# A change to a kernel

A Trainium2 kernel in Tile for eight cores. Each change is traced through the code before it is run; then its result is given, and at the end why.

## The inputs

From the reference program:

~~~python
kernel_name = 'mk_decoder_postln_d1_seqx_r4_0be323'
~~~

The reference program's inputs, by name, type and shape, before any split over the cores:

~~~text
x: bfloat16 [16, 256, 256]
ctx_1024: bfloat16 [16, 256, 256]
L0_attn_A: bfloat16 [256]
L0_attn_B: bfloat16 [256, 256]
L0_attn_W: bfloat16 [256, 256]
L0_attn_b: bfloat16 [256]
L0_xattn_Wq: bfloat16 [256, 256]
L0_xattn_bq: bfloat16 [256]
L0_xattn_Wk: bfloat16 [256, 256]
L0_xattn_bk: bfloat16 [256]
L0_xattn_Wv: bfloat16 [256, 256]
L0_xattn_bv: bfloat16 [256]
L0_xattn_Wo: bfloat16 [256, 256]
L0_xattn_bo: bfloat16 [256]
L0_ffn_router_w1: bfloat16 [256, 128]
L0_ffn_router_w2: bfloat16 [128, 16]
L0_ffn_w1: bfloat16 [16, 256, 512]
L0_ffn_w2: bfloat16 [16, 256, 512]
L0_ffn_w3: bfloat16 [16, 512, 256]
~~~

## The kernel

This version passes the check below.

~~~python
import numpy as np
import ml_dtypes
from contextlib import ExitStack
import concourse.bass as bass
from concourse import mybir
F32 = mybir.dt.float32
BF16 = mybir.dt.bfloat16
I32 = mybir.dt.int32
ACT = mybir.ActivationFunctionType
ALU = mybir.AluOpType
PSUM = bass.MemoryType.PSUM
WIN = 50
QW = 178
NPM = 5
def input_shard_spec():
    ax = ("core_a", "core_b", "hbm")
    return {"x": (ax, None, None), "ctx_1024": (ax, None, None)}
def _consts():
    pos = np.arange(256, dtype=np.float64)
    inv = 1.0 / 10000.0 ** (np.arange(0, 16, 2) / 16.0)
    fr = pos[None, :] * np.concatenate([inv, inv])[:, None]
    sgn = np.where(np.arange(16) < 8, -1.0, 1.0)[:, None]
    cos, sin = np.cos(fr), np.sin(fr) * sgn
    tabq = np.tile(np.concatenate([cos, sin], 0) / 4.0, (4, 1))
    tabkc = np.tile(cos, (8, 1))
    tabks = np.tile(sin, (8, 1))
    k = np.arange(128)[:, None]
    q = np.arange(QW)[None, :]
    m0 = (np.abs(q - k) <= WIN).astype(np.float64)
    m1 = (np.abs((q + 78) - (k + 128)) <= WIN).astype(np.float64)
    ex = np.zeros((128, 2, 128))
    for hf in range(2):
        for j in range(4):
            for i in range(32):
                ex[(hf * 4 + j) * 16 + i % 16, hf, j * 32 + i] = 1
    iota = np.tile(np.arange(256)[None, :], (128, 1))
    parts = [np.eye(128), tabq, tabkc, tabks, m0, m1, ex.reshape(128, 256), iota]
    return np.concatenate(parts, 1).astype(ml_dtypes.bfloat16)
def kernel(tc, ins, outs):
    nc = tc.nc
    PE, DVE, SC, GP = nc.tensor, nc.vector, nc.scalar, nc.gpsimd
    out = outs[0]
    cb_np = _consts()
    NCB = cb_np.shape[1]
    cb = nc.inline_tensor(cb_np, name="cb")
    cf_np = np.zeros((128, 130), np.float32)
    cf_np[:, :128] = np.eye(128)
    cf_np[:, 128] = np.arange(128)
    cf_np[:, 129] = np.arange(128) + 128
    cf = nc.inline_tensor(cf_np, name="cf")
    ti = nc.inline_tensor(np.tile(np.arange(256, dtype=np.int32)[None, :], (16, 1)), name="ti")
    with ExitStack() as st:
        cp = st.enter_context(tc.tile_pool(name="cp", bufs=1))
        wp = st.enter_context(tc.tile_pool(name="wp", bufs=1))
        rp = st.enter_context(tc.tile_pool(name="rp", bufs=2))
        psA = st.enter_context(tc.tile_pool(name="psA", bufs=2, space=PSUM))
        psB = st.enter_context(tc.tile_pool(name="psB", bufs=2, space=PSUM))
        psC = st.enter_context(tc.tile_pool(name="psC", bufs=1, space=PSUM))
        def pA2():
            return psA.tile([128, 1024], F32, tag="A", name="psA2")
        half = []
        def pA(dt=F32):
            if not half:
                t = pA2()
                half.extend([t[:, 512:1024], t[:, 0:512]])
            v = half.pop()
            return v if dt == F32 else v.bitcast(BF16)
        def pB(dt=F32):
            t = psB.tile([128, 512], F32, tag="B", name="psB1")
            return t[:]
        cd = psC.tile([128, 1024], F32, name="cd")
        def pD(dt=F32):
            v = cd[:, 512:1024]
            return v if dt == F32 else v.bitcast(BF16)
        cbt = cp.tile([128, NCB], BF16, name="cbt")
        def shared(tag, nm, kb=4):
            return cp.tile([128, kb * 512], BF16, tag=tag, name=nm)
        s5 = shared("S5", "xcn")
        xn = s5[:, 0:1024].rearrange("p (a b) -> p a b", a=4)
        cn = s5[:, 1024:2048].rearrange("p (a b) -> p a b", a=4)
        wn = {}
        s1 = shared("S1", "wn1")
        s3 = shared("S3", "wn2")
        s2 = shared("S2", "wtr")
        s4 = shared("S4", "xcT")
        s6 = shared("S6", "vaug")
        s7 = shared("S7", "kqcat", 8)
        def part(t, i, a=2):
            return t[:, i * 512:(i + 1) * 512].rearrange("p (a b) -> p a b", a=a)
        for i, n in enumerate(("L0_attn_B", "L0_attn_W", "L0_xattn_Wq", "L0_xattn_Wk")):
            wn[n] = part(s1, i)
        for i, n in enumerate(("L0_xattn_Wv", "L0_xattn_Wo")):
            wn[n] = part(s3, i)
        rows = cp.tile([1, 6, 256], BF16, name="rows")
        cft = cp.tile([128, 130], F32, name="cft")
        tit = cp.tile([16, 256], I32, name="tit")
        rw1 = cp.tile([128, 2, 128], BF16, name="rw1")
        rw2 = cp.tile([128, 16], BF16, name="rw2")
        def wload(eng, n):
            eng.dma_start(out=wn[n], in_=ins[n][:, :].rearrange("(j p) f -> p j f", p=128))
        def xload(b):
            nc.sync.dma_start(out=xn[:, 2 * b:2 * b + 2, :], in_=ins["x"][b].rearrange("(h p) d -> p h d", p=128))
        xload(0)
        nc.scalar.dma_start(out=cbt[:, 0:128], in_=cb[:, 0:128])
        wload(nc.sync, "L0_attn_B")
        nc.scalar.dma_start(out=cn, in_=ins["ctx_1024"][:, :, :].rearrange("b (h p) d -> p (b h) d", p=128))
        for i, n in enumerate(("L0_attn_A", "L0_xattn_bk", "L0_attn_b", "L0_xattn_bq", "L0_xattn_bv", "L0_xattn_bo")):
            nc.gpsimd.dma_start(out=rows[0:1, i, :], in_=ins[n][:].rearrange("(o d) -> o d", o=1))
        wload(nc.sync, "L0_attn_W")
        xload(1)
        wload(nc.scalar, "L0_xattn_Wk")
        wload(nc.sync, "L0_xattn_Wq")
        nc.scalar.dma_start(out=cbt[:, 128:], in_=cb[:, 128:])
        wload(nc.sync, "L0_xattn_Wv")
        nc.sync.dma_start(out=cft[:], in_=cf[:, :])
        wload(nc.sync, "L0_xattn_Wo")
        nc.sync.dma_start(out=rw1[:], in_=ins["L0_ffn_router_w1"][:, :].rearrange("(j p) f -> p j f", p=128))
        nc.sync.dma_start(out=rw2[:], in_=ins["L0_ffn_router_w2"][:, :])
        nc.sync.dma_start(out=tit[:], in_=ti[:, :])
        wg = []
        for g in range(4):
            wt = wp.tile([128, 12288], BF16, name=f"wt{g}")
            v = (wt[:, 0:4096].rearrange("p (e j f) -> p e j f", e=4, j=2),
                 wt[:, 4096:8192].rearrange("p (e j f) -> p e j f", e=4, j=2),
                 wt[:, 8192:12288].rearrange("p (e j f) -> p e j f", e=4, j=4))
            wg.append(v)
            for t, n in zip(v, ("L0_ffn_w1", "L0_ffn_w2", "L0_ffn_w3")):
                nc.sync.dma_start(out=t, in_=ins[n][g * 4:(g + 1) * 4].rearrange("e (j p) f -> p e j f", p=128))
        o = 128
        ident = cbt[:, 0:128]
        tabq = cbt[:, o:o + 256]; o += 256
        tabkc = cbt[:, o:o + 256]; o += 256
        tabks = cbt[:, o:o + 256]; o += 256
        mask = cbt[:, o:o + 2 * QW]; o += 2 * QW
        expand = cbt[:, o:o + 256]; o += 256
        iota = cbt[:, o:o + 256]
        identf = cft[:, 0:128]
        ones = cp.tile([1, 256], BF16, name="ones")
        DVE.memset(ones[:], 1.0)
        mhalf = cp.tile([128, 2], F32, name="mhalf")
        DVE.memset(mhalf[:], -0.5)
        vaug = s6[:].rearrange("p (a h i) -> p a h i", a=4, i=32)
        GP.memset(s6[:], 1.0)
        rw1f = None
        rw2f = cp.tile([128, 16], F32, name="rw2f")
        pms = []
        for i in range(NPM):
            pm = cp.tile([128, 1336], BF16, name=f"pm{i}")
            pms.append(pm)
        xT = s4[:, 0:1024].rearrange("p (a b) -> p a b", a=2)
        cT = s4[:, 1024:2048].rearrange("p (a b) -> p a b", a=2)
        def tr_act(src, dst, b, cpy):
            p = pA(BF16)
            for d in range(2):
                for t in range(2):
                    PE.transpose(p[:, d * 256 + t * 128:d * 256 + (t + 1) * 128], src[:, b * 2 + t, d * 128:(d + 1) * 128], ident)
            cpy(dst[:, :, b * 256:(b + 1) * 256], p[:, 0:512].rearrange("p (d t) -> p d t", d=2))
        def tr_w(n):
            p = pA(BF16)
            for k in range(2):
                for j in range(2):
                    PE.transpose(p[:, k * 256 + j * 128:k * 256 + (j + 1) * 128], wn[n][:, j, k * 128:(k + 1) * 128], ident)
            return p[:, 0:512]
        flat = lambda t: t.rearrange("p a b -> p (a b)")
        tr_act(xn, xT, 0, DVE.tensor_copy)
        BT = part(s2, 0)
        WT = part(s2, 1)
        SC.copy(flat(BT), tr_w("L0_attn_B"))
        cols = cp.tile([128, 10], F32, name="cols")
        bperm = cp.tile([1, 16, 32], BF16, name="bperm")
        bks = cp.tile([1, 16, 16], BF16, name="bks")
        pcol = pD()
        PE.matmul(pcol[:, 0:1], rows[:, 0, 0:128], ones[0:1, 0:1], start=True, stop=True)
        PE.matmul(pcol[:, 1:2], rows[:, 0, 128:256], ones[0:1, 0:1], start=True, stop=True)
        DVE.tensor_copy(cols[:, 0:2], pcol[:, 0:2])
        SC.copy(flat(WT), tr_w("L0_attn_W"))
        hT = cp.tile([128, 2, 512], BF16, name="hT")
        def ssm(b):
            cs = slice(b * 256, (b + 1) * 256)
            pu = pB()
            for n in range(2):
                for k in range(2):
                    PE.matmul(pu[:, n * 256:(n + 1) * 256], BT[:, k, n * 128:(n + 1) * 128], xT[:, k, cs], start=(k == 0), stop=(k == 1))
            for n in range(2):
                DVE.tensor_tensor_scan(hT[:, n, cs], cols[:, n:n + 1].broadcast_to([128, 256]),
                                       pu[:, n * 256:(n + 1) * 256], 0.0, ALU.mult, ALU.add)
        def rstd_of(mv, nm):
            ve = rp.tile([128, 2], F32, name="ve" + nm, tag="ve")
            r = rp.tile([128, 2], F32, name="rstd" + nm, tag="rstd")
            GP.tensor_scalar(ve[:], mv[:, :, 1], 1e-5, None, ALU.add)
            GP.tensor_tensor(r[:], ve[:], mhalf[:], ALU.pow)
            return r
        x1t = cp.tile([128, 1024], F32, tag="S8", name="x1")
        x1 = x1t[:].rearrange("p (a b) -> p a b", a=4)
        x1T = cp.tile([128, 2, 512], BF16, name="x1T")
        def ln1(b):
            mv = rp.tile([128, 2, 2], F32, name="mv1", tag="mv")
            py = pB()
            for h in range(2):
                t = 2 * b + h
                pys = py[:, h * 256:(h + 1) * 256]
                PE.matmul(pys, ones[0:1, 0:128], rows[0:1, 2, :], start=(h == 0), stop=False, skip_group_check=True)
                PE.matmul(pys, ident, xn[:, t, :], start=False, stop=False, skip_group_check=True)
            for n in range(2):
                for h in range(2):
                    t = 2 * b + h
                    PE.matmul(py[:, h * 256:(h + 1) * 256], hT[:, n, t * 128:(t + 1) * 128], WT[:, n, :], start=False, stop=(n == 1), skip_group_check=True)
            for h in range(2):
                bs = rp.tile([128, 6], F32, name="bs", tag="bs", bufs=4)
                DVE.bn_stats(bs[:], py[:, h * 256:(h + 1) * 256])
                DVE.bn_aggr(mv[:, h, :], bs[:])
            r = rstd_of(mv, "1")
            for h in range(2):
                DVE.tensor_scalar(x1[:, 2 * b + h, :], py[:, h * 256:(h + 1) * 256], mv[:, h, 0:1], r[:, h:h + 1], ALU.subtract, ALU.mult)
            pt = pB()
            for h in range(2):
                for d in range(2):
                    PE.transpose(pt[:, d * 256 + h * 128:d * 256 + (h + 1) * 128], x1[:, 2 * b + h, d * 128:(d + 1) * 128], identf)
            SC.copy(x1T[:, :, b * 256:(b + 1) * 256], pt.rearrange("p (d t) -> p d t", d=2))
        wkA = s2[:, 1024:1536].rearrange("p (k h i) -> p k h i", k=2, i=16)
        wkB = s2[:, 1536:2048].rearrange("p (k h i) -> p k h i", k=2, i=16)
        wq = cp.tile([128, 2, 16, 32], BF16, name="wq")
        wvT = part(s3, 2)
        woT = part(s3, 3)
        kr = cp.tile([128, 2, 512], BF16, name="kr")
        kcat = s7[:, 0:2048].rearrange("p (a b) -> p a b", a=4)
        qcat = s7[:, 2048:4096].rearrange("p (a b) -> p a b", a=4)
        def prep_k():
            hv = lambda i: rows[:, i, :].rearrange("o (h i) -> o h i", i=16)
            GP.tensor_copy(bks[:, :, 0:8], hv(1)[:, :, 8:16])
            GP.tensor_copy(bks[:, :, 8:16], hv(1)[:, :, 0:8])
            GP.tensor_copy(bperm[:, :, 0:16], hv(3))
            GP.tensor_copy(bperm[:, :, 16:24], hv(3)[:, :, 8:16])
            GP.tensor_copy(bperm[:, :, 24:32], hv(3)[:, :, 0:8])
            srcs = [bperm[:].rearrange("o h i -> o (h i)")[:, g * 128:(g + 1) * 128] for g in range(4)]
            srcs += [rows[:, 1, 0:128], rows[:, 1, 128:256]]
            srcs += [bks[:].rearrange("o h i -> o (h i)")[:, g * 128:(g + 1) * 128] for g in range(2)]
            pc = pD()
            for i, s in enumerate(srcs):
                PE.matmul(pc[:, i:i + 1], s, ones[0:1, 0:1], start=True, stop=True)
            SC.copy(cols[:, 2:10], pc[:, 0:8])
            pv = tr_w("L0_xattn_Wk").rearrange("p (k h i) -> p k h i", k=2, i=16)
            SC.copy(wkA, pv)
            SC.copy(wkB[:, :, :, 0:8], pv[:, :, :, 8:16])
            SC.copy(wkB[:, :, :, 8:16], pv[:, :, :, 0:8])
        def prep_q():
            pv = tr_w("L0_xattn_Wq").rearrange("p (k h i) -> p k h i", k=2, i=16)
            SC.copy(wq[:, :, :, 0:16], pv)
            SC.copy(wq[:, :, :, 16:24], pv[:, :, :, 8:16])
            SC.copy(wq[:, :, :, 24:32], pv[:, :, :, 0:8])
        def kproj(b):
            cs = slice(b * 256, (b + 1) * 256)
            for m in range(2):
                p = pA()
                for i, wk in enumerate((wkA, wkB)):
                    for k in range(2):
                        PE.matmul(p[:, i * 256:(i + 1) * 256], wk[:, k].rearrange("p h i -> p (h i)")[:, m * 128:(m + 1) * 128], cT[:, k, cs], start=(k == 0), stop=(k == 1))
                t1 = rp.tile([128, 256], BF16, name="t1", tag="t1")
                t2 = rp.tile([128, 256], BF16, name="t2", tag="t2")
                DVE.scalar_tensor_tensor(t1[:], p[:, 0:256], cols[:, 6 + m:7 + m], tabkc, ALU.add, ALU.mult)
                DVE.scalar_tensor_tensor(t2[:], p[:, 256:512], cols[:, 8 + m:9 + m], tabks, ALU.add, ALU.mult)
                DVE.tensor_tensor(kr[:, m, cs], t1[:], t2[:], ALU.add)
            for gg in range(2):
                p = pA()
                for i in range(2):
                    PE.matmul(p[:, i * 256:(i + 1) * 256], expand[:, i * 128:(i + 1) * 128], kr[:, gg, cs], start=True, stop=True)
                SC.copy(kcat[:, gg * 2:gg * 2 + 2, cs], p.rearrange("p (g t) -> p g t", g=2))
        def vproj(b):
            p = pA()
            for h in range(2):
                t = 2 * b + h
                ps = p[:, h * 256:(h + 1) * 256]
                for k in range(2):
                    PE.matmul(ps, cT[:, k, t * 128:(t + 1) * 128], wvT[:, k, :], start=(k == 0), stop=False)
                PE.matmul(ps, ones[0:1, 0:128], rows[0:1, 4, :], start=False, stop=True)
            for h in range(2):
                SC.copy(vaug[:, 2 * b + h, :, 0:16], p[:, h * 256:(h + 1) * 256].rearrange("p (h i) -> p h i", i=16))
        def qproj(b):
            cs = slice(b * 256, (b + 1) * 256)
            for gg in range(2):
                p = pB()
                for i in range(2):
                    g = gg * 2 + i
                    for k in range(2):
                        PE.matmul(p[:, i * 256:(i + 1) * 256], wq[:, k, g * 4:(g + 1) * 4, :].rearrange("p h i -> p (h i)"), x1T[:, k, cs], start=(k == 0), stop=(k == 1))
                for i in range(2):
                    g = gg * 2 + i
                    DVE.scalar_tensor_tensor(qcat[:, g, cs], p[:, i * 256:(i + 1) * 256], cols[:, 2 + g:3 + g], tabq, ALU.add, ALU.mult)
        attnT = cp.tile([128, 2, 512], BF16, name="attnT")
        pmi = [0]
        def attn(b):
            c = b * 256
            pvs = [pB(), pB()]
            blk = lambda t, w: t.rearrange("p (k w) -> p k w", w=w)[:, :, 0:QW]
            def scores(i):
                sc = cd[:] if i % 3 == 2 else pA2()[:]
                for kt in range(2):
                    for u in range(2):
                        j = (i % 2) * 2 + u
                        r = slice(32 * j, 32 * j + 32)
                        PE.matmul(sc[:, u * 512 + kt * 256:u * 512 + kt * 256 + QW], kcat[r, i // 2, c + kt * 128:c + (kt + 1) * 128],
                                  qcat[r, i // 2, c + 78 * kt:c + 78 * kt + QW], start=True, stop=True)
                return sc
            def softm(sc):
                pm = pms[pmi[0] % NPM]
                pmi[0] += 1
                v = blk(pm[:], 334)
                SC.activation(v, blk(sc, 256), ACT.Exp)
                m = mask.rearrange("p (o k w) -> p o k w", o=1, k=2).broadcast_to([128, 2, 2, QW])
                v4 = v.rearrange("p (u k) w -> p u k w", u=2)
                DVE.tensor_tensor(v4, v4, m, ALU.mult)
                return pm
            def pv(i, pm):
                for u in range(2):
                    h = i * 2 + u
                    for qt in range(2):
                        for kt in range(2):
                            o_ = u * 668 + kt * 256 + qt * 128
                            PE.matmul(pvs[qt][:, h * 32:h * 32 + 17], pm[:, o_:o_ + 128],
                                      vaug[:, b * 2 + kt, h, 0:17], start=(kt == 0), stop=(kt == 1))
            pl = []
            for i in range(8):
                pl.append(softm(scores(i)))
                if i >= 2:
                    pv(i - 2, pl[i - 2])
            pv(6, pl[6])
            pv(7, pl[7])
            p = pD(BF16)
            for qt in range(2):
                rec = rp.tile([128, 16], F32, name="rec", tag="rec")
                at = rp.tile([128, 256], BF16, name="at", tag="at")
                v = pvs[qt].rearrange("p (h w) -> p h w", w=32)
                DVE.reciprocal(rec[:], v[:, :, 16])
                DVE.tensor_tensor(at[:].rearrange("p (h w) -> p h w", w=16), v[:, :, 0:16],
                                  rec[:].rearrange("p (h o) -> p h o", o=1).broadcast_to([128, 16, 16]), ALU.mult)
                for d in range(2):
                    PE.transpose(p[:, d * 256 + qt * 128:d * 256 + (qt + 1) * 128], at[:, d * 128:(d + 1) * 128], ident)
            SC.copy(attnT[:, :, c:c + 256], p[:, 0:512].rearrange("p (d t) -> p d t", d=2))
        x2 = cp.tile([128, 4, 256], F32, name="x2")
        x2b = cp.tile([128, 4, 256], BF16, name="x2b")
        def post(b):
            x2p = rp.tile([128, 2, 256], F32, name="x2p", tag="x2p")
            mv = rp.tile([128, 2, 2], F32, name="mv2", tag="mv")
            p = pD()
            for h in range(2):
                t = 2 * b + h
                ps = p[:, h * 256:(h + 1) * 256]
                for d in range(2):
                    PE.matmul(ps, attnT[:, d, t * 128:(t + 1) * 128], woT[:, d, :], start=(d == 0), stop=False)
                PE.matmul(ps, ones[0:1, 0:128], rows[0:1, 5, :], start=False, stop=True)
            for h in range(2):
                t = 2 * b + h
                DVE.tensor_tensor(x2p[:, h, :], p[:, h * 256:(h + 1) * 256], x1[:, t, :], ALU.add)
                bs = rp.tile([128, 6], F32, name="bs", tag="bs", bufs=4)
                DVE.bn_stats(bs[:], x2p[:, h, :])
                DVE.bn_aggr(mv[:, h, :], bs[:])
            r = rstd_of(mv, "2")
            for h in range(2):
                t = 2 * b + h
                DVE.tensor_scalar(x2[:, t, :], x2p[:, h, :], mv[:, h, 0:1], r[:, h:h + 1], ALU.subtract, ALU.mult)
                GP.tensor_copy(x2b[:, t, :], x2[:, t, :])
            pt = pD()
            for h in range(2):
                for d in range(2):
                    PE.transpose(pt[:, d * 256 + h * 128:d * 256 + (h + 1) * 128], x2[:, 2 * b + h, d * 128:(d + 1) * 128], identf)
            hi = rp.tile([128, 512], BF16, name="hi", tag="hi")
            lo = rp.tile([128, 512], BF16, name="lo", tag="lo")
            SC.copy(hi[:], pt)
            DVE.tensor_tensor(lo[:], pt, hi[:], ALU.subtract)
            return hi, lo
        def router(b, hi, lo):
            ph = pD()
            for i, t in enumerate((hi, lo)):
                for k in range(2):
                    PE.matmul(ph[:, 0:256], rw1[:, k, :], t[:, k * 256:(k + 1) * 256], start=(i == 0 and k == 0), stop=(i == 1 and k == 1))
            th = rp.tile([128, 256], F32, name="th", tag="th")
            sh = rp.tile([128, 256], F32, name="sh", tag="sh")
            SC.activation(th[:], ph[:, 0:256], ACT.Tanh, scale=0.5)
            DVE.scalar_tensor_tensor(sh[:], th[:], 1.0, ph[:, 0:256], ALU.add, ALU.mult)
            pl = pD()
            PE.matmul(pl[0:16, 0:256], rw2f[:], sh[:], start=True, stop=True)
            lv = rp.tile([16, 320], F32, name="lv", tag="lv")
            lw = rp.tile([16, 256], F32, name="lw", tag="lw")
            DVE.scalar_tensor_tensor(lv[:, 0:256].bitcast(I32), pl[0:16, 0:256].bitcast(I32), -256, tit[:], ALU.bitwise_and, ALU.bitwise_or)
            nm = rp.tile([16, 1], F32, name="nm", tag="nm")
            cur = lv[:, 0:256]
            for r in range(8):
                v = lv[:, 256 + 8 * r:264 + 8 * r]
                DVE.max(v, cur)
                if r == 0:
                    GP.tensor_scalar(nm[:], lv[:, 256:257], -1.0, None, ALU.mult)
                if r < 7:
                    DVE.match_replace(lw[:], v, cur, -3.0e38)
                    cur = lw[:]
            return lv, nm
        def route(b, lv, nm):
            ez = rp.tile([16, 320], F32, name="ez", tag="ez")
            Z = rp.tile([16, 2], F32, name="Z", tag="Z")
            SC.activation(ez[:], lv[:], ACT.Exp, bias=nm[:, 0:1])
            ii = rp.tile([16, 64], I32, name="ii", tag="ii")
            idx = rp.tile([16, 64], BF16, name="idx", tag="idx")
            DVE.tensor_scalar(ii[:], lv[:, 256:320].bitcast(I32), 255, None, ALU.bitwise_and)
            DVE.tensor_copy(idx[:], ii[:])
            DVE.tensor_reduce(Z[:, 0:1], ez[:, 0:256], mybir.AxisListType.X, ALU.add)
            DVE.tensor_reduce(Z[:, 1:2], ez[:, 256:320], mybir.AxisListType.X, ALU.add)
            S2 = rp.tile([16, 1], F32, name="S2", tag="S2")
            DVE.scalar_tensor_tensor(S2[:], Z[:, 0:1], 1e-9, Z[:, 1:2], ALU.mult, ALU.add)
            DVE.reciprocal(S2[:], S2[:])
            wv = rp.tile([16, 64], BF16, name="wv", tag="wv")
            DVE.tensor_scalar(wv[:], ez[:, 256:320], S2[:, 0:1], None, ALU.mult)
            return idx, wv
        XTs, PTs = [], []
        Zl = []
        def gather(b, idx, wv):
            XT = shared("S1" if b == 0 else "S3", f"XT{b}")[:].rearrange("p (d e c) -> p d e c", d=2, e=16)
            PTt = cp.tile([128, 1024], F32, tag="S8", name="PT1")[:].bitcast(BF16) if b else shared("S4", "PT0")[:]
            PT = PTt.rearrange("p (e c) -> p e c", e=8)
            P = shared("S5", f"P{b}")[:].rearrange("p (d e c) -> p d e c", d=2, e=16)
            ib = rp.tile([128, 2, 512], BF16, name="ib", tag="ib", bufs=1)
            for eg in range(2):
                pi = pD()
                for e in range(8):
                    ee = eg * 8 + e
                    PE.matmul(pi[:, e * 64:(e + 1) * 64], ident[0:16, ee:ee + 1].broadcast_to([16, 128]), idx[:], start=True, stop=True)
                SC.copy(ib[:, eg, :], pi)
                for hf in range(2):
                    DVE.tensor_scalar(P[:, hf, eg * 8:(eg + 1) * 8, :].rearrange("p e c -> p (e c)"), ib[:, eg, :], cft[:, 128 + hf:129 + hf], None, ALU.is_equal)
                for dt in range(2):
                    pg = pB()
                    for hf in range(2):
                        PE.matmul(pg, x2b[:, b * 2 + hf, dt * 128:(dt + 1) * 128],
                                  P[:, hf, eg * 8:(eg + 1) * 8, :].rearrange("p e c -> p (e c)"), start=(hf == 0), stop=(hf == 1))
                    dst = XT[:, dt, eg * 8:(eg + 1) * 8, :].rearrange("p e c -> p (e c)")
                    (SC.copy if dt == 0 else DVE.tensor_copy)(dst, pg)
            pc = pD()
            for i, t in enumerate((idx, wv)):
                for par in range(2):
                    PE.matmul(pc[par * 64:(par + 1) * 64, i * 8:(i + 1) * 8], t[:], ident[0:16, par:16:2], start=True, stop=True)
            wc = rp.tile([128, 16], F32, name="wc", tag="wc")
            DVE.tensor_copy(wc[:], pc[:, 0:16])
            for p_ in range(8):
                DVE.tensor_scalar(PT[:, p_, :], iota, wc[:, p_:p_ + 1], wc[:, 8 + p_:9 + p_], ALU.is_equal, ALU.mult)
            XTs.append(XT)
            PTs.append(PT)
        def ffn(b):
            XT, PT = XTs[b], PTs[b]
            acc = cd[:, 0:512]
            Zt = shared("S6", f"Z{b}")[:].rearrange("p (e c) -> p e c", e=8)
            def combine(p_):
                for hf in range(2):
                    PE.matmul(acc[:, hf * 256:(hf + 1) * 256], PT[:, p_, hf * 128:(hf + 1) * 128], Zt[:, p_],
                              start=(p_ == 0 and hf == 0), stop=(p_ == 7), skip_group_check=True)
            for p_ in range(8):
                w1, w2, w3 = wg[p_ // 2]
                pa = pA2()
                pg, pv = pa[:, 0:512], pa[:, 512:1024]
                for w, pp in ((w1, pg), (w2, pv)):
                    for i in range(2):
                        e = 2 * p_ + i
                        for ft in range(4):
                            for dt in range(2):
                                PE.matmul(pp[:, i * 256 + ft * 64:i * 256 + (ft + 1) * 64], w[:, e % 4, dt, ft * 128:(ft + 1) * 128], XT[:, dt, e, :],
                                          start=(dt == 0), stop=(dt == 1))
                sg = rp.tile([128, 512], BF16, name="sg", tag="sg", bufs=3)
                SC.activation(sg[:], pg, ACT.Silu)
                hh = rp.tile([128, 8, 64], BF16, name="hh", tag="hh", bufs=3)
                DVE.tensor_tensor(hh[:].rearrange("p a b -> p (a b)"), pv, sg[:], ALU.mult)
                py = pB()
                for ft in range(4):
                    for i in range(2):
                        e = 2 * p_ + i
                        PE.matmul(py[i * 64:(i + 1) * 64, 0:256], hh[:, i * 4 + ft, :], w3[:, e % 4, ft, :], start=(ft == 0), stop=(ft == 3))
                (SC.copy if p_ % 2 else DVE.tensor_copy)(Zt[:, p_], py[:, 0:256])
                if p_ > 1:
                    combine(p_ - 2)
            combine(6)
            combine(7)
            return acc
        def tail(b, acc):
            fin = cp.tile([128, 512], BF16, name=f"fin{b}")
            x3p = rp.tile([128, 2, 256], F32, name="x3p", tag="x2p")
            mv = rp.tile([128, 2, 2], F32, name="mv3", tag="mv")
            for h in range(2):
                DVE.tensor_tensor(x3p[:, h, :], acc[:, h * 256:(h + 1) * 256], x2[:, 2 * b + h, :], ALU.add)
                bs = rp.tile([128, 6], F32, name="bs", tag="bs", bufs=4)
                DVE.bn_stats(bs[:], x3p[:, h, :])
                DVE.bn_aggr(mv[:, h, :], bs[:])
            r = rstd_of(mv, "3")
            for h in range(2):
                DVE.tensor_scalar(fin[:, h * 256:(h + 1) * 256], x3p[:, h, :], mv[:, h, 0:1], r[:, h:h + 1], ALU.subtract, ALU.mult)
            evt = shared("S7", "every0", 8) if b == 0 else wp.tile([128, 12288], BF16, tag="wt0", name="every1")
            ev = evt[:, 0:4096].rearrange("p (r f) -> p r f", r=8)
            with tc.collective(replica_groups=[list(range(8))], shared_outs=[ev], sems=1) as cc:
                (recv,) = cc.sems
                cc.remote_dma_broadcast_einops(ev, fin[:], remote_sem=recv, repeat="R p f -> S p R f")
                cc.wait_inc(recv, 16, acquire=[ev])
            for h, eng in ((0, nc.sync), (1, nc.scalar)):
                eng.dma_start(out=out[:, :, :].rearrange("(r b) (h p) d -> b h p r d", r=8, p=128)[b, h],
                              in_=ev[:, :, h * 256:(h + 1) * 256])
        ssm(0)
        tr_act(cn, cT, 0, SC.copy)
        prep_k()
        ln1(0)
        for pm in pms:
            GP.memset(pm[:], 0.0)
        kproj(0)
        prep_q()
        SC.copy(flat(wvT), tr_w("L0_xattn_Wv"))
        qproj(0)
        vproj(0)
        attn(0)
        SC.copy(flat(woT), tr_w("L0_xattn_Wo"))
        GP.tensor_scalar(rw2f[:], rw2[:], 0.5, None, ALU.mult)
        hl = post(0)
        rt = router(0, *hl)
        tr_act(xn, xT, 1, DVE.tensor_copy)
        ssm(1)
        tr_act(cn, cT, 1, SC.copy)
        ln1(1)
        kproj(1)
        vproj(1)
        qproj(1)
        attn(1)
        iw = route(0, *rt)
        gather(0, *iw)
        hl = post(1)
        rt = router(1, *hl)
        acc = ffn(0)
        iw = route(1, *rt)
        gather(1, *iw)
        tail(0, acc)
        acc = ffn(1)
        tail(1, acc)
~~~

## The check

Each version is built for the chip and then run in the instruction-level simulator with its race detector on. The run must end, and the outputs must be finite and agree with the reference within bounds. A version can fail by a data race, a semaphore race, a deadlock, NaN or inf, wrong values, a read of memory that it has not written, or a refusal by the build. The simulator fills memory that was never written with NaN and refuses most reads of bytes that still belong to an earlier tile. Tile gives a tile its slot at its first write; tiles of one tag take their slots in the order in which the code first writes them, while other ready work may be reordered; a deadlock over slots is found when the kernel is built.

## Change 1, to the kernel above

~~~diff
--- before.py
+++ after.py
@@ -1,6 +1,7 @@
 import numpy as np
 import ml_dtypes
 from contextlib import ExitStack
+from types import SimpleNamespace
 import concourse.bass as bass
 from concourse import mybir
 F32 = mybir.dt.float32
@@ -25,9 +26,9 @@
     tabkc = np.tile(cos, (8, 1))
     tabks = np.tile(sin, (8, 1))
     k = np.arange(128)[:, None]
-    q = np.arange(QW)[None, :]
+    q = np.arange(256)[None, :]
     m0 = (np.abs(q - k) <= WIN).astype(np.float64)
-    m1 = (np.abs((q + 78) - (k + 128)) <= WIN).astype(np.float64)
+    m1 = (np.abs(q - k - 128) <= WIN).astype(np.float64)
     ex = np.zeros((128, 2, 128))
     for hf in range(2):
         for j in range(4):
@@ -36,20 +37,11 @@
     iota = np.tile(np.arange(256)[None, :], (128, 1))
     parts = [np.eye(128), tabq, tabkc, tabks, m0, m1, ex.reshape(128, 256), iota]
     return np.concatenate(parts, 1).astype(ml_dtypes.bfloat16)
-def kernel(tc, ins, outs):
-    nc = tc.nc
-    PE, DVE, SC, GP = nc.tensor, nc.vector, nc.scalar, nc.gpsimd
-    out = outs[0]
-    cb_np = _consts()
-    NCB = cb_np.shape[1]
-    cb = nc.inline_tensor(cb_np, name="cb")
-    cf_np = np.zeros((128, 130), np.float32)
-    cf_np[:, :128] = np.eye(128)
-    cf_np[:, 128] = np.arange(128)
-    cf_np[:, 129] = np.arange(128) + 128
-    cf = nc.inline_tensor(cf_np, name="cf")
-    ti = nc.inline_tensor(np.tile(np.arange(256, dtype=np.int32)[None, :], (16, 1)), name="ti")
+def _body(kx, safe):
     with ExitStack() as st:
+        tc, nc, ins, out = kx.tc, kx.tc.nc, kx.ins, kx.out
+        cb, cf, ti = kx.cb, kx.cf, kx.ti
+        PE, DVE, SC, GP = nc.tensor, nc.vector, nc.scalar, nc.gpsimd
         cp = st.enter_context(tc.tile_pool(name="cp", bufs=1))
         wp = st.enter_context(tc.tile_pool(name="wp", bufs=1))
         rp = st.enter_context(tc.tile_pool(name="rp", bufs=2))
@@ -72,7 +64,7 @@
         def pD(dt=F32):
             v = cd[:, 512:1024]
             return v if dt == F32 else v.bitcast(BF16)
-        cbt = cp.tile([128, NCB], BF16, name="cbt")
+        cbt = cp.tile([128, 1920], BF16, name="cbt")
         def shared(tag, nm, kb=4):
             return cp.tile([128, kb * 512], BF16, tag=tag, name=nm)
         s5 = shared("S5", "xcn")
@@ -84,7 +76,7 @@
         s2 = shared("S2", "wtr")
         s4 = shared("S4", "xcT")
         s6 = shared("S6", "vaug")
-        s7 = shared("S7", "kqcat", 8)
+        s7 = shared("S7", "kqcat", 9)
         def part(t, i, a=2):
             return t[:, i * 512:(i + 1) * 512].rearrange("p (a b) -> p a b", a=a)
         for i, n in enumerate(("L0_attn_B", "L0_attn_W", "L0_xattn_Wq", "L0_xattn_Wk")):
@@ -131,12 +123,14 @@
         tabq = cbt[:, o:o + 256]; o += 256
         tabkc = cbt[:, o:o + 256]; o += 256
         tabks = cbt[:, o:o + 256]; o += 256
-        mask = cbt[:, o:o + 2 * QW]; o += 2 * QW
+        mask = cbt[:, o:o + 512]; o += 512
         expand = cbt[:, o:o + 256]; o += 256
         iota = cbt[:, o:o + 256]
         identf = cft[:, 0:128]
         ones = cp.tile([1, 256], BF16, name="ones")
         DVE.memset(ones[:], 1.0)
+        onec = cp.tile([128, 1], BF16, name="onec")
+        DVE.memset(onec[:], 1.0)
         mhalf = cp.tile([128, 2], F32, name="mhalf")
         DVE.memset(mhalf[:], -0.5)
         vaug = s6[:].rearrange("p (a h i) -> p a h i", a=4, i=32)
@@ -288,6 +282,34 @@
                     DVE.scalar_tensor_tensor(qcat[:, g, cs], p[:, i * 256:(i + 1) * 256], cols[:, 2 + g:3 + g], tabq, ALU.add, ALU.mult)
         attnT = cp.tile([128, 2, 512], BF16, name="attnT")
         pmi = [0]
+        mband = bass.AP(tensor=mask.tensor, offset=mask.offset, ap=[mask.ap[0], [0, 2], [334, 2], [1, QW]])
+        sums = cp.tile([128, 4, 16], F32, name="sums")
+        if safe:
+            mbias = cp.tile([128, 512], F32, name="mbias")
+            DVE.tensor_scalar(mbias[:], mask, -1.0, 1e9, ALU.add, ALU.mult)
+        def safe_pm(b, i):
+            pm = pms[pmi[0] % NPM]
+            pmi[0] += 1
+            c = b * 256
+            for u in range(2):
+                j = (i % 2) * 2 + u
+                r = slice(32 * j, 32 * j + 32)
+                for qt in range(2):
+                    S = pA()
+                    PE.matmul(S[:, 0:256], qcat[r, i // 2, c + qt * 128:c + (qt + 1) * 128], kcat[r, i // 2, c:c + 256], start=True, stop=True)
+                    sm = rp.tile([128, 256], F32, name="sm", tag="th")
+                    mx = rp.tile([128, 1], F32, name="mx", tag="mx")
+                    e = rp.tile([128, 256], BF16, name="e", tag="t1")
+                    DVE.tensor_tensor(sm[:], S[:, 0:256], mbias[:, qt * 256:(qt + 1) * 256], ALU.add)
+                    DVE.tensor_reduce(mx[:], sm[:], mybir.AxisListType.X, ALU.max)
+                    DVE.tensor_scalar(mx[:], mx[:], -1.0, None, ALU.mult)
+                    SC.activation(e[:], sm[:], ACT.Exp, bias=mx[:, 0:1])
+                    pt = pA(BF16)
+                    for kt in range(2):
+                        PE.transpose(pt[:, kt * 128:(kt + 1) * 128], e[:, kt * 128:(kt + 1) * 128], ident)
+                    DVE.tensor_copy(pm[:, u * 668:u * 668 + 512].rearrange("p (k x) -> p k x", k=2)[:, :, qt * 128:(qt + 1) * 128],
+                                    pt[:, 0:256].rearrange("p (k x) -> p k x", k=2))
+            return pm
         def attn(b):
             c = b * 256
             pvs = [pB(), pB()]
@@ -306,9 +328,8 @@
                 pmi[0] += 1
                 v = blk(pm[:], 334)
                 SC.activation(v, blk(sc, 256), ACT.Exp)
-                m = mask.rearrange("p (o k w) -> p o k w", o=1, k=2).broadcast_to([128, 2, 2, QW])
                 v4 = v.rearrange("p (u k) w -> p u k w", u=2)
-                DVE.tensor_tensor(v4, v4, m, ALU.mult)
+                DVE.tensor_tensor(v4, v4, mband, ALU.mult)
                 return pm
             def pv(i, pm):
                 for u in range(2):
@@ -320,7 +341,7 @@
                                       vaug[:, b * 2 + kt, h, 0:17], start=(kt == 0), stop=(kt == 1))
             pl = []
             for i in range(8):
-                pl.append(softm(scores(i)))
+                pl.append(safe_pm(b, i) if safe else softm(scores(i)))
                 if i >= 2:
                     pv(i - 2, pl[i - 2])
             pv(6, pl[6])
@@ -330,6 +351,8 @@
                 rec = rp.tile([128, 16], F32, name="rec", tag="rec")
                 at = rp.tile([128, 256], BF16, name="at", tag="at")
                 v = pvs[qt].rearrange("p (h w) -> p h w", w=32)
+                if not safe:
+                    SC.copy(sums[:, b * 2 + qt, :], v[:, :, 16])
                 DVE.reciprocal(rec[:], v[:, :, 16])
                 DVE.tensor_tensor(at[:].rearrange("p (h w) -> p h w", w=16), v[:, :, 0:16],
                                   rec[:].rearrange("p (h o) -> p h o", o=1).broadcast_to([128, 16, 16]), ALU.mult)
@@ -477,7 +500,17 @@
             combine(7)
             return acc
         def tail(b, acc):
-            fin = cp.tile([128, 512], BF16, name=f"fin{b}")
+            chk = b == 0 and not safe
+            W = 514 if chk else 512
+            fin = cp.tile([128, W], BF16, name=f"fin{b}")
+            if chk:
+                ok = rp.tile([128, 64], F32, name="ok", tag="ok")
+                okc = rp.tile([128, 1], F32, name="okc", tag="okc")
+                sf = sums[:].rearrange("p a b -> p (a b)")
+                DVE.tensor_scalar(ok[:], sf, 1e30, None, ALU.is_lt)
+                DVE.scalar_tensor_tensor(ok[:], sf, 1e-25, ok[:], ALU.is_gt, ALU.mult)
+                DVE.tensor_reduce(okc[:], ok[:], mybir.AxisListType.X, ALU.min)
+                DVE.tensor_copy(fin[:, 512:514], okc[:, 0:1].broadcast_to([128, 2]))
             x3p = rp.tile([128, 2, 256], F32, name="x3p", tag="x2p")
             mv = rp.tile([128, 2, 2], F32, name="mv3", tag="mv")
             for h in range(2):
@@ -488,8 +521,8 @@
             r = rstd_of(mv, "3")
             for h in range(2):
                 DVE.tensor_scalar(fin[:, h * 256:(h + 1) * 256], x3p[:, h, :], mv[:, h, 0:1], r[:, h:h + 1], ALU.subtract, ALU.mult)
-            evt = shared("S7", "every0", 8) if b == 0 else wp.tile([128, 12288], BF16, tag="wt0", name="every1")
-            ev = evt[:, 0:4096].rearrange("p (r f) -> p r f", r=8)
+            evt = shared("S7", "every0", 9) if b == 0 else wp.tile([128, 12288], BF16, tag="wt0", name="every1")
+            ev = evt[:, 0:8 * W].rearrange("p (r f) -> p r f", r=8)
             with tc.collective(replica_groups=[list(range(8))], shared_outs=[ev], sems=1) as cc:
                 (recv,) = cc.sems
                 cc.remote_dma_broadcast_einops(ev, fin[:], remote_sem=recv, repeat="R p f -> S p R f")
@@ -497,6 +530,12 @@
             for h, eng in ((0, nc.sync), (1, nc.scalar)):
                 eng.dma_start(out=out[:, :, :].rearrange("(r b) (h p) d -> b h p r d", r=8, p=128)[b, h],
                               in_=ev[:, :, h * 256:(h + 1) * 256])
+            if chk:
+                okr = rp.tile([128, 1], BF16, name="okr", tag="okr")
+                DVE.tensor_reduce(okr[:], ev[:, :, 512], mybir.AxisListType.X, ALU.min)
+                po = pD()
+                PE.matmul(po[0:1, 0:1], okr[:], onec[:], start=True, stop=True)
+                DVE.tensor_copy(kx.okn[:], po[0:1, 0:1])
         ssm(0)
         tr_act(cn, cT, 0, SC.copy)
         prep_k()
@@ -531,3 +570,20 @@
         tail(0, acc)
         acc = ffn(1)
         tail(1, acc)
+def kernel(tc, ins, outs):
+    nc = tc.nc
+    cb_np = _consts()
+    cb = nc.inline_tensor(cb_np, name="cb")
+    cf_np = np.zeros((128, 130), np.float32)
+    cf_np[:, :128] = np.eye(128)
+    cf_np[:, 128] = np.arange(128)
+    cf_np[:, 129] = np.arange(128) + 128
+    cf = nc.inline_tensor(cf_np, name="cf")
+    ti = nc.inline_tensor(np.tile(np.arange(256, dtype=np.int32)[None, :], (16, 1)), name="ti")
+    kx = SimpleNamespace(tc=tc, ins=ins, out=outs[0], cb=cb, cf=cf, ti=ti)
+    with tc.tile_pool(name="gp", bufs=1) as gp:
+        kx.okn = gp.tile([1, 1], I32, name="okn")
+        _body(kx, False)
+        n = nc.values_load(kx.okn[:], min_val=0, max_val=128)
+        with tc.If(n < 128, preferred_fallthrough_block=False):
+            _body(kx, True)
~~~

### Trace

1. Hunks in order.
 - Import: `SimpleNamespace`.
 - `_consts`: masks widen from 178 to 256 columns, and `m1` becomes |q−k−128| ≤ 50.
 - `kernel` becomes `_body(kx, safe)`.
 - `cbt` is 1920 columns; S7 is 9×512 elements; `mask` is 512 columns; `onec` is new.
 - `mband` (hand-built AP), `sums`, `mbias` (safe only) and `safe_pm` (tags th, mx, t1; PSUM tag A) are added.
 - `softm` uses `mband`; `attn` picks a path and copies the denominators to `sums`.
 - `tail`: `fin` is 514 wide when `chk`; ok/okc/okr are new; the collective row is 514; `po` sits in `cd`; `okn` is written.
 - New `kernel`: pool gp, the body once, `values_load`, then the body again inside `tc.If`.

2. Constant layout. 128 + 3·256 + 512 + 256 + 256 = 1920, which equals the `cbt` width. `mask` starts at 896, `expand` at 1408, `iota` at 1664 and ends at 1920. `cbt[:, 128:]` loads all of it, so the offsets agree.

3. Does `mband` pick the old values? Its dims are [0,2], [334,2], [1,178]. Block 0 reads mask columns 0..177 of `m0`. Block 1 starts at 334 = 256+78, so it is `m1` column q+78: |q+78−k−128|, the old expression. The last element is 334+177 = 511, inside the 512 columns. The partition dim is copied from `mask.ap[0]`, and later dims stay in the row, as the Trainium skill's SBUF page requires. Closed by `[334, 2], [1, QW]`.

4. `sums`. Each `SC.copy(sums[:, b * 2 + qt, :], v[:, :, 16])` fills 16 columns; b, qt = 0..1 fill all 64. Both `attn` calls are printed before `tail(0, acc)`, so the read `sf` has a writer for each byte. SC and DVE both read the `pvs` bank, but Tile orders two engines on one bank.

5. Flag arithmetic. `ok` is 1 when sum < 1e30, then multiplied by sum > 1e-25; the min gives `okc`; columns 512 and 513 of `fin` receive it. 8·514 = 4112 elements fit in 4608. `ev[:, :, 512]` is the flag of each rank, and `okr` is the min over eight. The one-column matmul sums 128 ones to 128.0 and copies to I32 128. All cores see the same data, so they branch alike. The range 0..128 of `values_load` holds. `okr` is BF16, but the reduction is a min that selects an existing 0 or 1; no rounding arises.

6. PSUM in the check. `po = pD()` is `cd[:, 512:1024]`, one bank; `acc` is the other bank. The matmul contracts over 128 partitions, M = 1, N = 1, all bf16, with `start=True`. No accumulation group of that bank is open then.

7. `safe_pm` slots. `pA` halves used before `attn(0)`: tr_act 1, tr_w 2, tr_act 1, prep_k 1, kproj 4, prep_q 1, wvT 1, vproj 1 = 12, even. Each trip takes S and pt, the two halves of one tile. 8·2·2 trips leave parity even. Between the `attn` calls: woT 1, tr_act 2, kproj 4, vproj 1 = 8, even, so `ffn` starts clean. `pvs` hold both B slots, and `safe_pm` takes none. No slot cycle appears.

8. `safe_pm` values. S is [query, key]. `mbias[:, 0:256]` uses `m0[p, c]` = |c−p| ≤ 50, right for queries 0..127. The second half is |c−p−128| ≤ 50, right for queries 128..255. The transposes give [key, query], stored at u·668 + kt·256 + qt·128, exactly the `o_` that `pv` reads. Operands are legal, and `mx` negation in place is elementwise. This closes with the address formula shared by both sides.

9. Space: do both bodies fit? Pools of the first body close with its `ExitStack`, so each body is summed alone; gp stays open. Bytes per partition, safe body, before padding:
 - cp: cbt 3840; S1–S6 24576; S7 9216; rows 3072; cft 520; tit 1024; rw1 512; rw2 32; ones 512; onec 2; mhalf 8; rw2f 64. Subtotal 43378.
 - pm 5·2672 = 13360 → 56738. cols 40, bperm 1024, bks 512 → 58314. hT, x1T, wq, kr, attnT 5·2048 and S8 4096 → 72650. x2 4096, x2b 2048 → 78794. mbias 512·4 = 2048 → 80842. fin0 and fin1 2048 → 82890. `sums` is never written when safe, so it is left out.
 - wp: 4·24576 = 98304.

10. rp with two buffers: ve 8, rstd 8, mv 16, t1 512, t2 512, rec 64, at 512, x2p 2048, hi 1024, lo 1024, th 1024, sh 1024, lv 1280, lw 1024, nm 4, ez 1280, Z 8, ii 256, idx 128, S2 4, wv 128, wc 64 = 11952; mx 4 → 11956; doubled 23912. Others: bs 4·24 = 96, ib 2048, sg 3·1024, hh 3·1024 = 8288. rp is 32200.

11. Total safe body: 82890 + 98304 + 32200 = 213394, plus okn 4. The Trainium skill's SBUF page gives 224 KiB less a 16 KiB descriptor carveout, about 208 KiB = 212992. The safe body is over by about 400 bytes unpadded; with small tiles padded to 32 bytes it comes to roughly 213960, near 970 over.

12. Does the same count let the passing code and the first body through? The old kernel: cbt 3528, S7 8192, no new tiles: 210000 unpadded, about 210476 padded, below 212992. The unsafe body adds cbt, S7, onec, sums, the wider fin, ok, okc, okr and okn: about 212780 padded, just inside. Only `mbias` and mx, net of the flag tiles, tip the safe body over. The count is consistent with the passing code.

13. Could early tiles give back space? `mbias` has a tag of its own, is written near the start and is read through `attn(1)`. The other tags of a bufs=1 pool keep their slot until the pool closes, as far as the printed interface tells. The whole weight set `wt0..wt3` is resident too. The exact usable limit is given only as approximate, which leaves some doubt.

14. The branch. The safe body sits in `tc.If`, whose instructions are still traced and allocated although n = 128 at run time would skip it. A space overflow there is thus met at build. How the builder treats a collective inside an `If` is not shown.

15. Weighing. Data flow, masks, flag and PSUM use close on the lines quoted. The remaining fault is the safe body's SBUF total, about 0.4 to 1 KiB over 208 KiB, met before any run. The forecast is a build refusal for lack of space, with doubt over the exact limit; should it fit, the riskiest new access is `mband`, closed by its last column 511.

Verdict before the run: the build refuses it (chance of passing: 37 in 100).

### Result

The version was refused by the build.

~~~text
ValueError: Not enough space for pool "rp" with 31.8125 kb per partition, max_allocated=0 in MemoryType.SB. There was 30.4375 kb per partition left
Pool allocated at kernel.py:54
~~~

## Trying a fix

Steps 9 to 11 found this. With 32-byte padding and `mx`, the safe body's `rp` is 32576 bytes, the message's 31.8125 kb; 30.4375 kb were left, so 1408 bytes are missing. `mbias` takes 2048; four `pm` tiles instead of five return 2688 there.

~~~diff
--- before.py
+++ after.py
@@ -139,5 +139,5 @@
         rw2f = cp.tile([128, 16], F32, name="rw2f")
         pms = []
-        for i in range(NPM):
+        for i in range(4 if safe else NPM):
             pm = cp.tile([128, 1336], BF16, name=f"pm{i}")
             pms.append(pm)
@@ -289,5 +289,5 @@
             DVE.tensor_scalar(mbias[:], mask, -1.0, 1e9, ALU.add, ALU.mult)
         def safe_pm(b, i):
-            pm = pms[pmi[0] % NPM]
+            pm = pms[pmi[0] % len(pms)]
             pmi[0] += 1
             c = b * 256
~~~

The safe body then has 1280 bytes to spare. `pv` trails `safe_pm` by two trips, so three tiles are live and a ring of four is enough; `pmi` starts at zero in each body. The unsafe body's 33152-byte `rp` is unchanged and fits by only about 32 bytes on the same count. What may still be hidden is the collective inside the `tc.If`, the hand-built `mband`, or the scheduling of the second body. Chance of passing: 60 in 100.

The patched version passed the check.

The run confirms that the freed bytes let both bodies build and that the check then ends cleanly, with the collective inside `tc.If`; the patched version was not run on a chip. It cures the shortfall. The safe path gives up one `pm` buffer. The inputs likely give 128, so the safe path's values stay untested. The first body was built untrimmed, so it fits, by the same count with about 32 bytes left.

## Why change 1 failed

A pool's bytes per partition must fit in what the pools already open leave, and a branch that is not taken at run time still needs its space at build. That is how the message reads for `_body(kx, True)`. Before the change there was one body, with no `mbias` and with a smaller S7 and a smaller `cbt`: about 210500 bytes by the same count.

On a chip. The build refuses this version, so no program exists and nothing reaches a chip.

The trace in hindsight. The forecast was right. Steps 9 to 12 decided it by adding the safe body's tiles against the limit.

Step 9 is likely false in "so it is left out": counting the 256 bytes of `sums` puts the limit at 212832, which admits the first body's 212800; leaving it out puts it at 212576, which would have refused the first body. Step 11's "near 970 over" is therefore false: the shortfall is 1408. The rest of the difference is that the limit is about 160 bytes below 212992 and that the padded sum was some 20 bytes low. Step 11's unpadded total of 213394, and with it "over by about 400 bytes", lacks the same 256 bytes of `sums`: counted, it is about 660 over. Step 15's "about 0.4 to 1 KiB over 208 KiB" rests on the same sums and is false too: the body exceeds 212992 by 1248 bytes with `sums` counted.

The refusal settles the doubts of steps 13 and 14 about space: the limit refuses this body, and space inside `tc.If` is claimed at build. The patched version settles the other doubt of step 14: the builder accepts a collective inside an `If`. No second fault showed, and `mband` of step 3 built and ran.

To carry over. When a change builds a second copy of a body under a run-time branch in a kernel nearly filling SBUF, add up each copy's pools separately, with tiles rounded up to 32 bytes and slots multiplied in. Count every tile that the copy requests, even one that its path never writes.
